# A change to a kernel

A Trainium2 kernel in Tile. Each change is traced through the code before it is run; then its result is given, and at the end why.

## The inputs

The reference program's inputs, by name, type and shape:

~~~text
x: float32 [4, 512, 512]
ctx_2048: float32 [4, 512, 512]
mask_BxS2_bk0: bool [4, 512]
L0_attn_q_w: float32 [512, 512]
L0_attn_q_b: float32 [512]
L0_attn_kv_w: float32 [1024, 512]
L0_attn_kv_b: float32 [1024]
L0_attn_o_w: float32 [512, 512]
L0_xattn_gamma: float32 []
L0_ffn_w_gate: float32 [2048, 512]
L0_ffn_w_up: float32 [2048, 512]
L0_ffn_w_down: float32 [512, 2048]
L1_attn_Wqkv: float32 [512, 1536]
L1_attn_bqkv: float32 [1536]
L1_attn_Wo: float32 [512, 512]
L1_attn_bo: float32 [512]
L1_ffn_gate_up_packed: int32 [2816, 64]
L1_ffn_gate_up_scales: float16 [4, 2816]
L1_ffn_down_packed: int32 [512, 176]
L1_ffn_down_scales: float16 [11, 512]
~~~

## The kernel

This version passes the check below.

~~~python
import math
from contextlib import ExitStack
import numpy as np
import concourse.bass as bass
import concourse.tile as tile
from concourse import mybir
from concourse.masks import make_identity
F32 = mybir.dt.float32
F32R = mybir.dt.float32r
F16 = mybir.dt.float16
BF16 = mybir.dt.bfloat16
I32 = mybir.dt.int32
U8 = mybir.dt.uint8
AF = mybir.ActivationFunctionType
ALU = mybir.AluOpType
AX = mybir.AxisListType
PSUM = bass.MemoryType.PSUM
B, S, D = 4, 512, 512
P = 128
NT = 4
MAGIC = 12582912.0
RSQRT_SEED = float(0x5F3759DF)
O_BUFS, T_BUFS, X_BUFS, W_BUFS = 69, 13, 12, 4
D_NEXT = 7
B_NEXT = 13
F_LOAD = 5
F_SCALED, F_ACT, F_PAIR, F_DOWN = 1, 5, 3, 9
ORDER = "A0 A1 A2 A3 B0 B1 B2 B3 C0 C1 C2 C3 D0 D1 D2 D3 E0 E1 E2 E3 F0 F1 F2 F3"
BESIDE = [("A1", "A3", "C0"), ("A3", "B0", ("B", 0)), ("B0", "B2", "C"), ("C3", "D0", "D"), ("E2", "E2", "F")]
class Pipe:
    def __init__(self):
        self.todo = []
    def later(self, n, fn, *args):
        self.todo.append([n, fn, args])
    def tick(self):
        now, self.todo = self.todo, []
        keep = []
        for e in now:
            e[0] -= 1
            if e[0] > 0:
                keep.append(e)
            else:
                e[1](*e[2])
        self.todo = keep + self.todo
    def drain(self):
        while self.todo:
            self.tick()
            yield
class Net:
    def __init__(self, ctx, tc, args):
        self.tc = tc
        self.nc = tc.nc
        self.a = args
        self.n = 0
        pool = lambda name, **kw: ctx.enter_context(tc.tile_pool(name=name, **kw))
        self.const = pool("const", bufs=1)
        self.op = pool("op", bufs=O_BUFS)
        self.tp = pool("tp", bufs=T_BUFS)
        self.xp = pool("xp", bufs=X_BUFS)
        self.wp_ = pool("wp", bufs=W_BUFS)
        self.small = pool("small", bufs=4)
        self.psum = pool("psum", bufs=8, space=PSUM)
        nc = self.nc
        self.ident = self.c("ident", [P, P])
        make_identity(nc, self.ident)
        self.ident16 = self.c("ident16", [P, P], BF16)
        nc.vector.tensor_copy(self.ident16, self.ident)
        self.ones = self.c("ones", [P, P])
        nc.gpsimd.memset(self.ones, 1.0)
        scratch = lambda name, shape: nc.dram_tensor(name, shape, F32, kind="Internal").ap()
        self.had_scratch = scratch("had_scratch", (2, 2048, 512))
        self.xd = [args["x"]] + [scratch(f"x{i}", (B, S, D)) for i in range(1, 6)] + [args["out"]]
        self.bg = {}
        self.gu, self.dn = {}, []
        self.pre = {}
        self.w1 = {}
        self.mean, self.scale = {}, {}
        self.tern = {name: {} for name in self.TERNARY}
    def uid(self, s):
        self.n += 1
        return f"{s}_{self.n}"
    def sb(self, pool, tag, name, dt, cols):
        return pool.tile([P, 2048 // mybir.dt.size(dt)], dt, tag=tag, name=self.uid(name))[:, :cols]
    def o(self, name, dt=F32, cols=512):
        return self.sb(self.op, "o", name, dt, cols)
    def t(self, name, dt=F32, cols=512):
        return self.sb(self.tp, "t", name, dt, cols)
    def x(self, name):
        return self.sb(self.xp, "x", name, F32, 512)
    def w(self, name, dt=F32):
        return self.sb(self.wp_, "w", name, dt, 512)
    def s(self, tag, cols, bufs=4):
        return self.small.tile([P, cols], F32, tag=tag, bufs=bufs, name=self.uid(tag))
    def c(self, name, shape, dt=F32):
        return self.const.tile(shape, dt, tag=name, name=name)
    def pa(self, name):
        return self.psum.tile([P, 512], F32, tag="p", name=self.uid(name))
    def pb(self, name, dt=F32):
        return self.psum.tile([P, 2048 // mybir.dt.size(dt)], dt, tag="p", name=self.uid(name))
    def split(self, src, name, lo_eng=None, hi_eng=None):
        nc = self.nc
        hi = self.o(name + "h", F32R)
        lo = self.o(name + "l", F32R)
        if hi_eng is None or hi_eng is nc.scalar:
            nc.scalar.copy(hi, src)
        else:
            hi_eng.tensor_copy(hi, src)
        (lo_eng or nc.vector).tensor_tensor(lo, src, hi.bitcast(F32), ALU.subtract)
        return hi, lo
    def mm3(self, out, pairs, start=True):
        nc = self.nc
        n = len(pairs)
        for i, ((lh, ll), (rh, rl)) in enumerate(pairs):
            nc.tensor.matmul(out, lh, rh, start=start and i == 0, stop=False)
            nc.tensor.matmul(out, lh, rl, start=False, stop=False)
            nc.tensor.matmul(out, ll, rh, start=False, stop=i == n - 1)
    @staticmethod
    def cols(pair, c):
        return pair[0][:, c], pair[1][:, c]
    def rsqrt(self, ve, s):
        nc = self.nc
        sh, y, t = s[:, 0:4], s[:, 4:8], s[:, 8:12]
        nc.vector.tensor_scalar(sh.bitcast(I32), ve.bitcast(I32), 1, None, ALU.logical_shift_right)
        nc.vector.tensor_scalar(y.bitcast(I32), sh.bitcast(I32), -1.0, RSQRT_SEED, ALU.mult, ALU.add)
        for _ in range(3):
            nc.vector.tensor_tensor(t, y, y, ALU.mult)
            nc.vector.scalar_tensor_tensor(t, t, -0.5, ve, ALU.mult, ALU.mult)
            nc.vector.scalar_tensor_tensor(y, t, 1.5, y, ALU.add, ALU.mult)
        return y
    def ln_stats(self, y, i, ln):
        nc = self.nc
        nc.vector.bn_stats(ln[:, 8:14], y)
        nc.vector.bn_aggr(ln[:, 2 * i : 2 * i + 2], ln[:, 8:14])
    def ln_tile(self):
        return self.s("ln", 32, 3)
    def ln_rsqrt(self, ln):
        nc = self.nc
        ve = ln[:, 16:20]
        nc.vector.tensor_scalar(ve, ln[:, 0:8].rearrange("p (i two) -> p i two", two=2)[:, :, 1], 1e-5, None, ALU.add)
        self.rsqrt(ve, ln[:, 20:32])
    def finish(self, pipe, ys, ln, phase, b):
        nc = self.nc
        self.ln_rsqrt(ln)
        def norm(i):
            nc.vector.tensor_scalar(ys[i], ys[i], ln[:, 2 * i : 2 * i + 1], ln[:, 24 + i : 25 + i], ALU.subtract, ALU.mult)
        def store(i):
            nc.sync.dma_start(self.xd[phase + 1][b, i * P : (i + 1) * P, :], ys[i])
        for i in range(NT):
            pipe.later(3, norm, i)
            pipe.later(4, store, i)
    def transpose4(self, srcs, j, name):
        pt = self.pb(name)
        for i in range(NT):
            self.nc.tensor.transpose(pt[:, i * P : (i + 1) * P], srcs[i][:, j * P : (j + 1) * P], self.ident)
        return pt
    def load(self, t, ap):
        self.nc.sync.dma_start(t, ap)
        return t
    def load_x(self, phase, b):
        return [self.load(self.x("x"), self.xd[phase][b, i * P : (i + 1) * P, :]) for i in range(NT)]
    def load_pairs(self, pipe, srcs, name, res, lag=3):
        fs = [self.load(self.o(name), ap) for ap in srcs]
        for n, f in enumerate(fs):
            pipe.later(lag + n // 2, lambda f=f: res.append(self.split(f, name, lo_eng=self.nc.gpsimd)))
    def feature_major(self, pipe, x, name, res):
        for k in range(NT):
            pipe.tick()
            pt = self.transpose4(x, k, name)
            pipe.later(1, lambda pt=pt: res.append(self.split(pt, name)))
            yield
    def l0_attn_weights(self):
        nc, a = self.nc, self.a
        self.qkb = self.c("qkb", [P, 12])
        nc.sync.dma_start(self.qkb, a["qkv_b"])
        rows = lambda n: [a[n][k * P : (k + 1) * P, :] for k in range(NT)]
        srcs = [("xT", [a["x_t"][0, k * P : (k + 1) * P, :] for k in range(NT)]), ("wq", rows("qw_t")), ("ow", rows("ow_t")), ("vw", rows("vw")), ("wk", rows("kw_t"))]
        fs = {}
        for n, name in [(k, m) for g in ((0, 1), (2, 3), (4,)) for k in range(NT) for m in g]:
            nm, src = srcs[name]
            fs[nm, n] = self.load(self.o(nm), src[n])
        self.rope_cos = self.load(self.o("rope_cos"), a["rope_cos"])
        self.rope_sin = self.load(self.o("rope_sin"), a["rope_sin"])
        nc.vector.tensor_scalar(self.qkb[:, 0:NT], self.qkb[:, 0:NT], P ** -0.5, None, ALU.mult)
        self.wp = {}
        for i, ((nm, k), f) in enumerate(fs.items()):
            self.wp[nm, k] = self.split(f, nm, lo_eng=nc.vector if i % 3 else nc.gpsimd)
        self.pre["xT", 0] = [self.wp["xT", k] for k in range(NT)]
        self.wqk = [[self.wp[nm, k] for k in range(NT)] for nm in ("wq", "wk")]
    def l0_attn_wvo(self, pipe):
        nc = self.nc
        self.wvo = []
        ow, vw = [[self.wp[nm, k] for k in range(NT)] for nm in ("ow", "vw")]
        for m in range(NT):
            pipe.tick()
            ps = self.pa("wvo")
            self.mm3(ps, [(self.cols(vw[k], slice(m * P, (m + 1) * P)), ow[k]) for k in range(NT)])
            pipe.later(1, lambda ps=ps: self.wvo.append(self.split(ps, "wvo")))
            yield
    def l0_attn_bvo(self):
        nc = self.nc
        ow = [self.wp["ow", k] for k in range(NT)]
        ps = self.pb("bvo")
        for k in range(NT):
            bvb = self.t("bvb", cols=P)
            nc.vector.tensor_scalar(bvb, self.ones, self.qkb[:, 8 + k : 9 + k], None, ALU.mult)
            bp = self.t("bvp", F32R, 256)
            nc.vector.tensor_copy(bp[:, 0:P], bvb)
            nc.vector.tensor_tensor(bp[:, P:256], bvb, bp.bitcast(F32)[:, 0:P], ALU.subtract)
            for n, (l, r) in enumerate(((0, 0), (0, 1), (1, 0))):
                nc.tensor.matmul(ps, bp[:, l * P : l * P + P], ow[k][r], start=k == 0 and n == 0, stop=k == 3 and n == 2)
        self.bvo = self.o("bvo")
        nc.scalar.copy(self.bvo, ps)
        self.wp = {}
    def l0_attn(self, b):
        nc, a = self.nc, self.a
        pipe = Pipe()
        xT = self.pre.pop(("xT", b))
        qk = ([], [])
        def evac(ps, w, m):
            z = self.t("z")
            nc.scalar.activation(z, ps, AF.Identity, bias=self.qkb[:, w * NT + m : w * NT + m + 1], scale=1.0 if w else P ** -0.5)
            sw = self.t("sw")
            nc.sync.dma_start(sw[0:64, :], z[64:128, :])
            nc.sync.dma_start(sw[64:128, :], z[0:64, :])
            def turn():
                nc.vector.tensor_tensor(z, z, self.rope_cos, ALU.mult)
                nc.gpsimd.tensor_tensor(sw, sw, self.rope_sin, ALU.mult)
            def join():
                nc.gpsimd.tensor_tensor(z, z, sw, ALU.add)
                qk[w].append(self.split(z, "qk"))
            pipe.later(2, turn)
            pipe.later(3, join)
        for w in range(2):
            for m in range(NT):
                pipe.tick()
                ps = self.pa("qk")
                self.mm3(ps, [(self.cols(self.wqk[w][k], slice(m * P, (m + 1) * P)), xT[k]) for k in range(NT)])
                pipe.later(1, evac, ps, w, m)
                yield
            if b == 0 and w == 0:
                yield from self.l0_attn_wvo(pipe)
        if b + 1 < B:
            self.load_pairs(pipe, [a["x_t"][b + 1, k * P : (k + 1) * P, :] for k in range(NT)], "xT", self.pre.setdefault(("xT", b + 1), []))
        v = []
        for i in range(NT):
            pipe.tick()
            ps = self.pa("v")
            self.mm3(ps, [(self.cols(xT[k], slice(i * P, (i + 1) * P)), self.wvo[k]) for k in range(NT)])
            pipe.later(1, lambda ps=ps: v.append(self.split(ps, "v")))
            yield
        x = self.load_x(0, b)
        yield from pipe.drain()
        if b == 0:
            self.l0_attn_bvo()
        yield "next"
        q, k = qk
        sm = self.s("asm", 12)
        es = []
        def soft(ps, i):
            nc.vector.tensor_reduce(sm[:, i : i + 1], ps, AX.X, ALU.max, negate=True)
            e = self.o("ae")
            nc.scalar.activation(e, ps, AF.Exp, bias=sm[:, i : i + 1], accum_out=sm[:, 4 + i : 5 + i])
            es.append(e)
        for i in range(NT):
            pipe.tick()
            ps = self.pa("as")
            self.mm3(ps, [(self.cols(q[m], slice(i * P, (i + 1) * P)), k[m]) for m in range(NT)])
            nc.gpsimd.tensor_tensor(x[i], x[i], self.bvo, ALU.add)
            pipe.later(1, soft, ps, i)
            yield
        yield from pipe.drain()
        nc.vector.reciprocal(sm[:, 8:12], sm[:, 4:8])
        pT = []
        yield from self.feature_major(pipe, es, "ap", pT)
        yield from pipe.drain()
        yield from self.value_rows(pipe, pT, v, x, sm[:, 8:12], 0, b)
    def value_rows(self, pipe, pT, v, x, r, phase, b):
        nc = self.nc
        ln = self.ln_tile()
        def add(ps, i):
            nc.vector.scalar_tensor_tensor(x[i], ps, r[:, i : i + 1], x[i], ALU.mult, ALU.add)
            self.ln_stats(x[i], i, ln)
        for i in range(NT):
            pipe.tick()
            ps = self.pa("pv")
            self.mm3(ps, [(self.cols(pT[j], slice(i * P, (i + 1) * P)), v[j]) for j in range(NT)])
            pipe.later(1, add, ps, i)
            yield
        yield from pipe.drain()
        self.finish(pipe, x, ln, phase, b)
        yield from pipe.drain()
    def l0_xattn_ctx(self, b):
        nc, a = self.nc, self.a
        k = []
        pipe = Pipe()
        def pair(f):
            k.append(self.split(f, "k", lo_eng=nc.gpsimd))
        for n in range(NT):
            pipe.tick()
            pipe.later(3, pair, self.load(self.t("kf"), a["ctx"][b, n * P : (n + 1) * P, :]))
            yield
            yield
        yield from pipe.drain()
        cT = [self.load(self.o("cT"), a["ctx_t"][b, k * P : (k + 1) * P, :]) for k in range(NT)]
        self.pre["ctx", b] = k, cT
    def l0_xattn(self, b):
        nc = self.nc
        pipe = Pipe()
        x = self.load_x(1, b)
        yield from self.bg["B", b]
        k, cT = self.pre.pop(("ctx", b))
        ln = self.ln_tile()
        us = {}
        def scaled(n):
            hi, lo = self.o("qh", F32R), self.o("ql", F32R)
            nc.scalar.activation(hi, x[n], AF.Copy, scale=0.125)
            nc.vector.scalar_tensor_tensor(lo, x[n], 0.125, hi.bitcast(F32), ALU.mult, ALU.subtract)
            us[n] = hi, lo
        def soft(ps, sm, h, i, es):
            nc.vector.tensor_reduce(sm[:, h : h + 1], ps, AX.X, ALU.max, negate=True)
            e = self.o("be")
            nc.scalar.activation(e, ps, AF.Exp, bias=sm[:, h : h + 1], accum_out=sm[:, 2 + h : 3 + h])
            es[h].append(e)
        def norm(sm, es, i):
            nc.vector.reciprocal(sm[:, 4:6], sm[:, 2:4])
            for h in range(2):
                nc.gpsimd.tensor_scalar(es[h][i], es[h][i], sm[:, 4 + h : 5 + h], 1.0, ALU.mult, ALU.mult)
        def turn(n, es, j, po):
            pTs = []
            for h in range(2):
                pt = self.transpose4(es[h], j, "bT")
                pT = self.t("bpT")
                (nc.scalar.copy if h == 0 or j % 2 else nc.vector.tensor_copy)(pT, pt)
                pTs.append(pT)
            pipe.later(1, out, n, j, po, pTs)
        def out(n, j, po, pTs):
            if j == 0:
                po.append(self.pb("bo"))
            for h in range(2):
                c = n * P + h * 64
                nc.tensor.matmul(po[0][h * 64 : h * 64 + 64, :], cT[j][:, c : c + 64], pTs[h], start=j == 0, stop=j == NT - 1)
            if j == NT - 1:
                pipe.later(1, add, n, po[0])
        def add(n, ps):
            nc.vector.scalar_tensor_tensor(x[n], ps, self.gamma, x[n], ALU.mult, ALU.add)
            self.ln_stats(x[n], n, ln)
        scaled(0)
        yield
        scaled(1)
        yield
        for n in range(NT):
            u, es, po = us.pop(n), [[], []], []
            for i in range(NT):
                pipe.tick()
                if (n, i) == (0, 2) and b + 1 < B:
                    self.bg["B", b + 1] = self.l0_xattn_ctx(b + 1)
                if b + 1 < B and ("B", b + 1) in self.bg:
                    next(self.bg["B", b + 1], None)
                if i == 0 and n + 2 < NT:
                    scaled(n + 2)
                sm = self.s("bsm", 6, 8)
                ps = [self.pa("bs") for h in range(2)]
                for m, (l, r) in enumerate(((0, 0), (1, 0), (0, 1))):
                    for h in range(2):
                        q = slice(h * 64, h * 64 + 64)
                        nc.tensor.matmul(ps[h], u[l][q, i * P : (i + 1) * P], k[n][r][q, :], start=m == 0, stop=m == 2)
                for h in range(2):
                    pipe.later(1, soft, ps[h], sm, h, i, es)
                pipe.later(1, norm, sm, es, i)
                pipe.later(6, turn, n, es, i, po)
                yield "next" if 4 * n + i == B_NEXT else None
        yield from pipe.drain()
        self.finish(pipe, x, ln, 1, b)
        yield from pipe.drain()
    TERNARY = ("wg_t", "wu_t", "wd_t")
    def ternary_chunks(self, name):
        w = self.a[name]
        return [(k, c, w[k * P : (k + 1) * P, c * 512 : (c + 1) * 512]) for c in range(w.shape[1] // 512) for k in range(w.shape[0] // P)]
    def l0_ffn_scales(self):
        nc = self.nc
        self.had = self.c("had", [P, P], F32R)
        self.had16 = self.load(self.c("had16", [P, P]), self.a["had16"])
        f = self.w("had")
        nc.gpsimd.dma_start(f[:, 0:P], self.a["had"])
        pipe = Pipe()
        pipe.later(3, nc.vector.tensor_copy, self.had, f[:, 0:P])
        for name in self.TERNARY:
            chunks = self.ternary_chunks(name)
            part = self.c(name + "_abs", [P, len(chunks)])
            def absum(f, n):
                nc.vector.tensor_reduce(part[:, n : n + 1], f, AX.X, ALU.add, apply_absolute_value=True)
            for n, (k, c, ap) in enumerate(chunks):
                pipe.tick()
                pipe.later(1, absum, self.load(self.w("tw"), ap), n)
                yield
            yield from pipe.drain()
            m = self.c(name + "_mean", [P, 4])
            nc.vector.tensor_reduce(m[:, 2:3], part, AX.X, ALU.add)
            yield
            ps = self.pb("tot")
            nc.tensor.matmul(ps[:, 0:1], self.ones, m[:, 2:3], start=True, stop=True)
            yield
            nc.vector.tensor_scalar(m[:, 0:1], ps[:, 0:1], 1.0 / (len(chunks) * P * 512), 1e-5, ALU.mult, ALU.max)
            nc.vector.reciprocal(m[:, 1:2], m[:, 0:1])
            self.mean[name], self.scale[name] = m[:, 0:1], m[:, 1:2]
    def l0_ffn_weights(self):
        nc = self.nc
        yield from self.bg["C0"]
        pipe = Pipe()
        order = [("wg_t", x) for x in self.ternary_chunks("wg_t")]
        up = [("wu_t", x) for x in self.ternary_chunks("wu_t")]
        order = [e for c in range(4) for e in order[4 * c : 4 * c + 4] + up[4 * c : 4 * c + 4]]
        order += [("wd_t", x) for x in self.ternary_chunks("wd_t")]
        cur = []
        def quant(name, k, c, f):
            nc.vector.tensor_scalar(f, f, self.scale[name], MAGIC, ALU.mult, ALU.add)
            nc.vector.tensor_scalar(f, f, MAGIC + 1.0, MAGIC - 1.0, ALU.min, ALU.max)
            pipe.later(1, put, name, k, c, f)
        def put(name, k, c, f):
            if not cur:
                cur.append(self.o("tb", BF16, 1024))
            o = cur[0][:, 0:512] if len(cur) == 1 else cur[0][:, 512:1024]
            cur.append(o)
            nc.scalar.activation(o, f, AF.Copy, bias=-MAGIC)
            self.tern[name][k, c] = o
            if len(cur) == 3:
                cur.clear()
        for name, (k, c, ap) in order:
            pipe.tick()
            pipe.later(1, quant, name, k, c, self.load(self.w("tw"), ap))
            yield
        yield from pipe.drain()
    def l0_ffn(self, b):
        nc = self.nc
        pipe = Pipe()
        x = self.load_x(2, b)
        self.need("C", lambda: "wd_t" in self.scale)
        yield
        yield
        cm = self.s("cm", 40, 2)
        am, a1, sc, cs, f2 = (cm[:, 4 * n : 4 * n + 4] for n in range(5))
        for i in range(NT):
            nc.vector.tensor_reduce(am[:, i : i + 1], x[i], AX.X, ALU.max, apply_absolute_value=True)
            if i % 2:
                yield
        nc.gpsimd.tensor_scalar(a1, am, 1e-5, 1.0 / 128.0, ALU.max, ALU.mult)
        nc.vector.reciprocal(sc, a1)
        nc.vector.tensor_scalar(cs, a1, self.mean["wu_t"], 1.0 / math.sqrt(2048.0), ALU.mult, ALU.mult)
        dgs = self.t("dg")
        for i in range(NT):
            nc.vector.tensor_scalar(dgs[:, i * P : (i + 1) * P], self.ident, a1[:, i : i + 1], None, ALU.mult)
        qs = []
        for i in range(NT):
            f = self.t("qf")
            nc.vector.tensor_scalar(f, x[i], sc[:, i : i + 1], MAGIC, ALU.mult, ALU.add)
            q = self.t("q", BF16, 512)
            nc.vector.tensor_scalar(q, f, MAGIC, 127.0, ALU.subtract, ALU.min)
            qs.append(q)
            if i % 2:
                yield
        ps = self.pb("arow")
        nc.tensor.matmul(ps, self.ones, dgs, start=True, stop=True)
        arow = self.o("arow")
        nc.scalar.activation(arow, ps, AF.Copy, scale=self.mean["wg_t"])
        yield
        qT = []
        for k in range(0, NT, 2):
            pt = self.pb("qT", BF16)
            for kk in range(2):
                for i in range(NT):
                    nc.tensor.transpose(pt[:, kk * 512 + i * P : kk * 512 + (i + 1) * P], qs[i][:, (k + kk) * P : (k + kk + 1) * P], self.ident16)
            q = self.o("qT", BF16, 1024)
            nc.scalar.copy(q, pt)
            qT += [q[:, 0:512], q[:, 512:1024]]
            yield
        scratch = self.had_scratch[b % 2]
        def gate(o, pg, pu):
            g = self.t("g")
            nc.vector.tensor_tensor(g, pg, arow, ALU.mult)
            nc.scalar.activation(g, g, AF.Silu)
            pipe.later(2, up, o, pu, g)
        def up(o, pu, g):
            nc.vector.tensor_tensor(g, pu, g, ALU.mult)
            hi, lo = self.t("hh", F32R), self.t("hl", F32R)
            nc.scalar.copy(hi, g)
            nc.gpsimd.tensor_tensor(lo, g, hi.bitcast(F32), ALU.subtract)
            pipe.later(2, had, o, hi, lo)
        def had(o, hi, lo):
            ph = self.pb("ph")
            nc.tensor.matmul(ph, self.had, hi, start=True, stop=False)
            nc.tensor.matmul(ph, self.had, lo, start=False, stop=True)
            pipe.later(1, keep, o, ph)
        def keep(o, ph):
            w = self.t("hw")
            nc.scalar.copy(w, ph)
            pipe.later(2, lambda: nc.sync.dma_start(scratch[o * P : (o + 1) * P, :], w))
        tern = self.tern
        for o in range(16):
            pipe.tick()
            c, m = o // 4, slice((o % 4) * P, (o % 4) * P + P)
            self.need("C", lambda: (3, c) in tern["wu_t"])
            pg, pu = self.pa("pg"), self.pa("pu")
            for k in range(NT):
                nc.tensor.matmul(pg, tern["wg_t"][k, c][:, m], qT[k], start=k == 0, stop=k == NT - 1)
            for k in range(NT):
                nc.tensor.matmul(pu, tern["wu_t"][k, c][:, m], qT[k], start=k == 0, stop=k == NT - 1)
            pipe.later(1, gate, o, pg, pu)
            yield "next" if o == 6 else None
        yield from pipe.drain()
        z = [self.load(self.o("z"), scratch.rearrange("(i c b) t -> c i b t", i=16, c=16)[c]) for c in range(16)]
        ln = self.ln_tile()
        yield
        yield
        q2T = {}
        def amax(am, i, g, ps, fs):
            nc.vector.tensor_reduce(am[:, g : g + 1], ps, AX.X, ALU.max, apply_absolute_value=True)
            f = self.o("q2f")
            nc.scalar.copy(f, ps)
            fs.append(f)
        def scales(am, i, fs):
            a2, s2 = am[:, 4:5], am[:, 5:6]
            nc.vector.tensor_reduce(a2, am[:, 0:4], AX.X, ALU.max)
            nc.vector.tensor_scalar(a2, a2, cs[:, i : i + 1], None, ALU.mult)
            nc.vector.tensor_scalar(a2, a2, 1e-5, 1.0 / 128.0, ALU.max, ALU.mult)
            nc.vector.reciprocal(s2, a2)
            nc.vector.tensor_scalar(s2, s2, cs[:, i : i + 1], None, ALU.mult)
            nc.gpsimd.tensor_scalar(f2[:, i : i + 1], a2, self.mean["wd_t"], None, ALU.mult)
            for half in range(2):
                pipe.later(1 + half, quant, i, half, fs, s2)
        def quant(i, half, fs, s2):
            q = self.t("q2", BF16, 1024)
            for g in range(2):
                f = fs[half * 2 + g]
                (nc.gpsimd if half else nc.vector).tensor_scalar(f, f, s2, MAGIC, ALU.mult, ALU.add)
                nc.vector.tensor_scalar(q[:, g * 512 : g * 512 + 512], f, MAGIC, 127.0, ALU.subtract, ALU.min)
            pipe.later(2, turn, i, half, q)
        def turn(i, half, q):
            pt = self.pb("q2T", BF16)
            for c in range(8):
                nc.tensor.transpose(pt[:, c * P : (c + 1) * P], q[:, c * P : (c + 1) * P], self.ident16)
            pipe.later(1, flip, i, half, pt)
        def flip(i, half, pt):
            q = self.o("q2T", BF16, 1024)
            nc.scalar.copy(q, pt)
            q2T[i, half] = q
            if half:
                pipe.later(2, down, i)
        def down(i):
            ps = self.pb("dn")
            for c in range(16):
                nc.tensor.matmul(ps, q2T[i, c // 8][:, (c % 8) * P : (c % 8) * P + P], tern["wd_t"][c, 0], start=c == 0, stop=c == 15)
            pipe.later(1, add, i, ps)
        def add(i, ps):
            nc.vector.scalar_tensor_tensor(x[i], ps, f2[:, i : i + 1], x[i], ALU.mult, ALU.add)
            self.ln_stats(x[i], i, ln)
        self.need("C", lambda: (15, 0) in tern["wd_t"])
        for i in range(NT):
            am2, fs = self.s("am2", 6), []
            for g in range(4):
                pipe.tick()
                ps = self.pb("had2")
                for c in range(4):
                    nc.tensor.matmul(ps[:, c * P : (c + 1) * P], z[g * 4 + c][:, i * P : (i + 1) * P], self.had16, start=True, stop=True)
                pipe.later(1, amax, am2, i, g, ps, fs)
                yield
            pipe.later(2, scales, am2, i, fs)
        yield "next"
        yield from pipe.drain()
        self.finish(pipe, x, ln, 2, b)
        yield from pipe.drain()
    def l1_attn_weights(self):
        nc, a = self.nc, self.a
        b1 = self.load(self.c("b1", [P, 16]), a["bqkv"])
        nc.vector.tensor_scalar(b1[:, 12:16], b1[:, 0:NT], 32.0 ** -0.5, None, ALU.mult)
        self.b1 = b1
        self.thr = self.load(self.c("thr", [P, 8]), a["thr"])
        self.m10k = self.c("m10k", [P, 1])
        nc.gpsimd.memset(self.m10k, -10000.0)
        self.negm = self.c("negm", [P, P], BF16)
        nc.gpsimd.memset(self.negm, -1e30)
        nc.gpsimd.affine_select(self.negm, self.negm, pattern=[[1, P]], compare_op=ALU.is_gt, fill=0.0, base=0, channel_multiplier=-1)
        f = self.w("after")
        nc.gpsimd.memset(f[:, 0:P], 1.0)
        nc.gpsimd.affine_select(f[:, 0:P], f[:, 0:P], pattern=[[-1, P]], compare_op=ALU.is_gt, fill=0.0, base=0, channel_multiplier=1)
        self.after = self.c("after", [P, P], F32R)
        nc.scalar.copy(self.after, f[:, 0:P])
        self.onesr = self.c("onesr", [P, P], F32R)
        nc.vector.tensor_copy(self.onesr, self.ones)
        pipe = Pipe()
        order = [(c, k, a["wqkv"][k * P : (k + 1) * P, c * 512 : (c + 1) * 512]) for c in (0, 1, 2) for k in range(NT)]
        order += [(3, k, a["wo"][k * P : (k + 1) * P, :]) for k in range(NT)]
        def put(c, k, f):
            self.w1[k, c] = self.split(f, "w1", lo_eng=nc.vector)
        for c, k, ap in order:
            pipe.tick()
            pipe.later(1, put, c, k, self.load(self.w("w1"), ap))
            yield
        yield from pipe.drain()
        ps = self.pb("bo1")
        for k in range(NT):
            bvb = self.t("bvb", cols=P)
            nc.vector.tensor_scalar(bvb, self.ones, b1[:, 8 + k : 9 + k], None, ALU.mult)
            bp = self.t("bvp", F32R, 256)
            nc.vector.tensor_copy(bp[:, 0:P], bvb)
            nc.vector.tensor_tensor(bp[:, P:256], bvb, bp.bitcast(F32)[:, 0:P], ALU.subtract)
            for n, (l, r) in enumerate(((0, 0), (0, 1), (1, 0))):
                nc.tensor.matmul(ps, bp[:, l * P : l * P + P], self.w1[k, 3][r], start=k == 0 and n == 0, stop=k == 3 and n == 2)
        self.bo1 = self.load(self.o("bo1"), a["bo"].to_broadcast([P, 512]))
        yield
        yield
        nc.vector.tensor_tensor(self.bo1, ps, self.bo1, ALU.add)
        self.w1["done"] = True
    def l1_attn(self, b):
        nc = self.nc
        pipe = Pipe()
        x = self.load_x(3, b)
        yield
        yield
        yield
        xT = []
        yield from self.feature_major(pipe, x, "dx", xT)
        self.need("D", lambda: (3, 2) in self.w1)
        st = {}
        def project(w, m):
            ps = self.pa("dq")
            self.mm3(ps, [(self.cols(self.w1[k, w], slice(m * P, (m + 1) * P)), xT[k]) for k in range(NT)])
            pipe.later(1, pair, w, m, ps)
        def pair(w, m, ps):
            f = self.t("dqf")
            if w == 0:
                nc.scalar.activation(f, ps, AF.Identity, bias=self.b1[:, 12 + m : 13 + m], scale=32.0 ** -0.5)
            else:
                nc.scalar.activation(f, ps, AF.Identity, bias=self.b1[:, NT + m : NT + m + 1])
            hi, lo = self.t("dqh", F32R), self.t("dql", F32R)
            nc.scalar.copy(hi, f)
            nc.gpsimd.tensor_tensor(lo, f, hi.bitcast(F32), ALU.subtract)
            pipe.later(1, stack, w, m, hi, lo)
        def stack(w, m, hi, lo):
            for h in range(4):
                k3 = self.o("stk")
                for r, src in enumerate((hi, lo, hi) if w == 0 else (hi, hi, lo)):
                    (nc.gpsimd if r == 2 else nc.sync).dma_start(k3[r * 32 : r * 32 + 32, :], src[h * 32 : h * 32 + 32, :].bitcast(F32))
                st[w, m * 4 + h] = k3[0:96, :].bitcast(F32R)
        v, vp = [], []
        def values(ps):
            f, hi, lo = self.o("dv"), self.o("dvh", F32R), self.o("dvl", F32R)
            nc.scalar.copy(f, ps)
            nc.scalar.copy(hi, f)
            nc.vector.tensor_tensor(lo, f, hi.bitcast(F32), ALU.subtract)
            v.append(f)
            vp.append((hi, lo))
        yield from pipe.drain()
        for w in range(2):
            pipe.tick()
            project(w, 0)
            yield
        for i in range(NT):
            pipe.tick()
            ps = self.pa("dv")
            self.mm3(ps, [(self.cols(xT[k], slice(i * P, (i + 1) * P)), self.w1[k, 2]) for k in range(NT)])
            pipe.later(1, values, ps)
            yield
        self.need("D", lambda: "done" in self.w1)
        dm = self.s("dm", 256, 2)
        nm, den, em, rd = (dm[:, 64 * n : 64 * n + 64] for n in range(4))
        oT, cur, suf, half = [], [], {}, []
        def later_sum(i):
            ps = self.pb("suf")
            todo = [(self.after, vp[i][0]), (self.after, vp[i][1])]
            for j in range(i + 1, NT):
                todo += [(self.onesr, vp[j][0]), (self.onesr, vp[j][1])]
            for n, (l, r) in enumerate(todo):
                nc.tensor.matmul(ps, l, r, start=n == 0, stop=n == len(todo) - 1)
            pipe.later(1, keep_sum, i, ps)
        def keep_sum(i, ps):
            suf[i] = self.o("suf")
            nc.scalar.copy(suf[i], ps)
        def scores(hh):
            q3, k3 = st.pop((0, hh)), st.pop((1, hh))
            p01, p2, p3 = self.pa("ds"), self.pa("ds"), self.pa("ds")
            place = ((p01, 0), (p01, 256), (p2, 0), (p3, 0))
            for i, (ps, o) in enumerate(place):
                w = o + P * (i + 1)
                nc.tensor.matmul(ps[:, w - P : w], self.ident16, self.negm, start=i != 1, stop=False, skip_group_check=True)
            tiles = []
            for i, (ps, o) in enumerate(place):
                w = max(256, P * (i + 1))
                nc.tensor.matmul(ps[:, o : o + w], q3[:, i * P : (i + 1) * P], k3[:, 0:w], start=False, stop=True, skip_group_check=True)
                tiles.append(ps[:, o : o + P * (i + 1)])
            pipe.later(1, soft, hh, tiles)
        def soft(hh, tiles):
            n4 = nm[:, hh * 4 : hh * 4 + 4]
            e02, e1, e3 = self.t("de"), self.t("de"), self.t("de")
            es = [e02[:, 0:P], e1[:, 0 : 2 * P], e02[:, P:512], e3]
            for i in range(NT):
                ps = tiles[i]
                nc.vector.tensor_reduce(n4[:, i : i + 1], ps, AX.X, ALU.max, negate=True)
                nc.vector.tensor_tensor(n4[:, i : i + 1], n4[:, i : i + 1], self.thr[:, i : i + 1], ALU.min)
                nc.scalar.activation(es[i], ps, AF.Exp, bias=n4[:, i : i + 1], accum_out=den[:, hh * 4 + i : hh * 4 + i + 1])
            pipe.later(1, turn, hh, es)
        def turn(hh, es):
            for n, js in enumerate(((0,), (1, 3), (2,))):
                pt, o = half.pop() if n == 2 and hh % 2 else (self.pb("dT"), 0)
                at = []
                for j in js:
                    for i in range(j, NT):
                        nc.tensor.transpose(pt[:, o + (i - j) * P : o + (i - j + 1) * P], es[i][:, j * P : (j + 1) * P], self.ident)
                    at.append((hh, j, o))
                    o += (NT - j) * P
                if o < 512:
                    half.append((pt, o))
                    continue
                if n == 2:
                    at.append((hh - 1, 2, 0))
                f = self.o("dpT")
                (nc.vector.tensor_copy if n == 1 else nc.scalar.copy)(f, pt)
                for hj, j, o in at:
                    cur.append((j, hj, f[:, o : o + (NT - j) * P]))
            if hh % 4 == 3:
                pipe.later(1, values_out, cur[:])
                cur.clear()
        def values_out(cur):
            po = self.pb("do")
            for j, hj, p in sorted(cur, key=lambda c: c[:2]):
                h = hj % 4
                nc.tensor.matmul(po[h * 32 : h * 32 + 32, j * P :], v[j][:, hj * 32 : hj * 32 + 32], p, start=j == 0, stop=j == NT - 1)
            pipe.later(1, keep_out, po)
        def keep_out(po):
            f = self.o("doT")
            nc.scalar.copy(f, po)
            oT.append(f)
        for hh in range(16):
            pipe.tick()
            if hh % 4 < 2 and hh < 12:
                project(hh % 4, hh // 4 + 1)
            if hh < 4:
                later_sum(hh)
            scores(hh)
            yield "next" if hh == D_NEXT else None
        yield from pipe.drain()
        by_tile = lambda t: t.rearrange("p (h i) -> p i h", i=4)
        nc.scalar.activation(em, nm, AF.Exp, bias=self.m10k)
        cnt = self.thr[:, 4:8].unsqueeze(2).to_broadcast([P, 4, 16])
        nc.gpsimd.tensor_tensor(by_tile(rd), by_tile(em), cnt, ALU.mult)
        nc.gpsimd.tensor_tensor(rd, den, rd, ALU.add)
        nc.vector.reciprocal(rd, rd)
        os = []
        hv = lambda t: t.rearrange("p (h d) -> p h d", h=16)
        wide = lambda t, i: by_tile(t)[:, i, :].unsqueeze(2).to_broadcast([P, 16, 32])
        def merge(i, pt):
            o = self.o("do")
            nc.vector.tensor_tensor(o, pt, suf[i], ALU.add)
            nc.vector.tensor_tensor(hv(o), hv(o), wide(rd, i), ALU.mult)
            os.append(o)
        for i in range(NT):
            pipe.tick()
            nc.gpsimd.tensor_tensor(hv(suf[i]), hv(suf[i]), wide(em, i), ALU.mult)
            pipe.later(3, merge, i, self.transpose4(oT, i, "dto"))
            yield
        yield from pipe.drain()
        for i in range(NT):
            nc.gpsimd.tensor_tensor(x[i], x[i], self.bo1, ALU.add)
        oF = []
        yield from self.feature_major(pipe, os, "dF", oF)
        yield from pipe.drain()
        ln = self.ln_tile()
        def add(ps, i):
            nc.vector.tensor_tensor(x[i], ps, x[i], ALU.add)
            self.ln_stats(x[i], i, ln)
        for i in range(NT):
            pipe.tick()
            ps = self.pa("dy")
            self.mm3(ps, [(self.cols(oF[k], slice(i * P, (i + 1) * P)), self.w1[k, 3]) for k in range(NT)])
            pipe.later(1, add, ps, i)
            yield
        yield from pipe.drain()
        self.finish(pipe, x, ln, 3, b)
        yield from pipe.drain()
    def l1_xattn_weights(self):
        nc = self.nc
        self.row0 = self.c("row0", [P, P], BF16)
        nc.gpsimd.memset(self.row0, 0.0)
        nc.gpsimd.memset(self.row0[0:1, :], 1.0)
    def l1_xattn(self, b):
        nc, a = self.nc, self.a
        pipe = Pipe()
        x = self.load_x(4, b)
        mk = self.t("mk", U8, 512)
        nc.sync.dma_start(mk, a["mask"][b : b + 1, :].to_broadcast([P, 512]))
        cT, cn, xT = [], [], []
        rows = lambda n: [a[n][b, k * P : (k + 1) * P, :] for k in range(NT)]
        self.load_pairs(pipe, rows("ctx_t"), "ecT", cT)
        yield
        em = self.s("em", 20, 2)
        valid = em[:, 16:17]
        pipe.tick()
        yield
        pen = self.t("pen", BF16, 512)
        nc.vector.tensor_scalar(pen, mk, 1.0, 1e30, ALU.subtract, ALU.mult)
        nc.vector.tensor_reduce(valid, mk, AX.X, ALU.max)
        yield from self.feature_major(pipe, x, "ex", xT)
        yield from pipe.drain()
        self.load_pairs(pipe, rows("ctx"), "ecn", cn)
        es = []
        scale = 512.0 ** -0.5
        def soft(ps, i):
            nc.vector.tensor_reduce(em[:, i : i + 1], ps, AX.X, ALU.max, negate=True)
            nc.vector.tensor_scalar(em[:, i : i + 1], em[:, i : i + 1], scale, None, ALU.mult)
            e = self.o("ee")
            nc.scalar.activation(e, ps, AF.Exp, bias=em[:, i : i + 1], scale=scale, accum_out=em[:, 4 + i : 5 + i])
            es.append(e)
        for i in range(NT):
            pipe.tick()
            ps = self.pa("es")
            nc.tensor.matmul(ps, self.row0, pen, start=True, stop=False)
            self.mm3(ps, [(self.cols(xT[k], slice(i * P, (i + 1) * P)), cT[k]) for k in range(NT)], start=False)
            pipe.later(3, soft, ps, i)
            yield
        yield "next"
        yield from pipe.drain()
        nc.vector.reciprocal(em[:, 8:12], em[:, 4:8])
        nc.vector.tensor_scalar(em[:, 8:12], em[:, 8:12], valid, None, ALU.mult)
        pT = []
        yield from self.feature_major(pipe, es, "ep", pT)
        yield from pipe.drain()
        yield from self.value_rows(pipe, pT, cn, x, em[:, 8:12], 4, b)
    def l1_ffn_weights(self):
        nc, a = self.nc, self.a
        pipe = Pipe()
        i4 = self.load(self.c("i4", [P, 3], I32), a["i4"])
        sh4, msk4, c6 = i4[:, 0:1], i4[:, 1:2], i4[:, 2:3]
        gs = self.load(self.c("gs16", [P, 88], F16), a["gu_s"])
        self.gs = self.c("gs", [P, 88])
        pipe.later(F_LOAD, nc.vector.tensor_copy, self.gs, gs)
        def bits(w):
            nc.vector.tensor_scalar(w, w, sh4, c6, ALU.logical_shift_left, ALU.arith_shift_right)
            nc.vector.tensor_scalar(w, w, msk4, None, ALU.bitwise_and)
            return w.bitcast(F32)
        def codes(i, u, w):
            self.gu[i, u] = self.o("gu", F32R)
            nc.vector.tensor_scalar(self.gu[i, u], bits(w), 2.0 ** 126, None, ALU.mult)
        def down(w, sc):
            f = bits(w)
            nc.vector.scalar_tensor_tensor(f, f, 2.0 ** 126, sc, ALU.mult, ALU.mult)
            self.dn.append(self.split(f, "p4", lo_eng=nc.gpsimd))
        for i in range(11):
            for u in range(2):
                pipe.tick()
                pipe.later(F_LOAD, codes, i, u, self.load(self.w("p4", I32), a["gu_p"][i, u]))
                yield
            pipe.tick()
            sc = self.load(self.t("p4s", F16), a["dn_s"][i : i + 1, :].to_broadcast([P, 512]))
            pipe.later(F_LOAD, down, self.load(self.w("p4", I32), a["dn_p"][i]), sc)
            yield
        yield from pipe.drain()
    def l1_ffn(self, b):
        nc = self.nc
        pipe = Pipe()
        x = self.load_x(5, b)
        yield
        yield
        xT = []
        yield from self.feature_major(pipe, x, "fx", xT)
        yield from pipe.drain()
        acc, y, hs = [], {}, {}
        def scaled(i, u, g, ps):
            s = self.gs[:, (i * 2 + u) * 4 + g : (i * 2 + u) * 4 + g + 1]
            if g == 0:
                y[u] = self.t("fg")
                nc.scalar.activation(y[u], ps, AF.Copy, scale=s)
            elif g == 3 and u == 0:
                y2 = self.t("fg2")
                nc.scalar.activation(y2, ps, AF.Copy, scale=s)
                y[u, 2] = y2
            else:
                nc.vector.scalar_tensor_tensor(y[u], ps, s, y[u], ALU.mult, ALU.add)
            if g == 3:
                o = y.pop(u)
                if (u, 2) in y:
                    nc.gpsimd.tensor_tensor(o, o, y.pop((u, 2)), ALU.add)
                pipe.later(F_ACT, *((up, i, o) if u else (gate, o)))
        def gate(o):
            nc.scalar.activation(o, o, AF.Silu)
            y["gate"] = o
        def up(i, o):
            nc.vector.tensor_tensor(o, o, y.pop("gate"), ALU.mult)
            pipe.later(F_PAIR, pair, i, o)
        def pair(i, o):
            hi, lo = self.t("fhh", F32R), self.t("fhl", F32R)
            nc.scalar.copy(hi, o)
            nc.gpsimd.tensor_tensor(lo, o, hi.bitcast(F32), ALU.subtract)
            for t in range(NT):
                pipe.later(F_DOWN + 2 * t, down, i, t, (hi, lo))
        def down(i, t, h):
            if len(acc) <= t:
                acc.append(self.pb("facc"))
            c = slice(t * P, (t + 1) * P)
            for n, (l, r) in enumerate(((0, 0), (0, 1), (1, 0))):
                nc.tensor.matmul(acc[t], h[l][:, c], self.dn[i][r], start=i == 0 and n == 0, stop=i == 10 and n == 2)
        for i in range(11):
            self.need("F", lambda: len(self.dn) > min(10, i + 1))
            for u in range(2):
                for g in range(4):
                    pipe.tick()
                    ps = self.pa("fg")
                    for n in range(2):
                        nc.tensor.matmul(ps, self.gu[i, u][:, g * P : (g + 1) * P], xT[g][n], start=n == 0, stop=n == 1)
                    pipe.later(F_SCALED, scaled, i, u, g, ps)
                    yield
        yield "next"
        x = self.load_x(5, b)
        yield from pipe.drain()
        fm = self.s("fm", 24, 2)
        ss, ve = fm[:, 0:4], fm[:, 4:8]
        for i in range(NT):
            sq = self.t("fsq")
            nc.scalar.activation(sq, acc[i], AF.Square, accum_out=ss[:, i : i + 1])
            if i % 2:
                yield
        nc.vector.tensor_scalar(ve, ss, 1.0 / 512.0, 1e-6, ALU.mult, ALU.add)
        r = self.rsqrt(ve, fm[:, 8:20])
        ln = self.ln_tile()
        for i in range(NT):
            nc.vector.scalar_tensor_tensor(x[i], acc[i], r[:, i : i + 1], x[i], ALU.mult, ALU.add)
            self.ln_stats(x[i], i, ln)
            if i % 2:
                yield
        self.finish(pipe, x, ln, 5, b)
        yield from pipe.drain()
    def need(self, key, ready):
        while not ready():
            if next(self.bg[key], "end") == "end":
                assert ready(), key
def lanes(order, task, step):
    todo = [(e.strip("+!"), e[0] == "+", max(1, e.count("!"))) for e in order]
    plain = [name for name, _, _ in todo]
    live, done = {}, set()
    n, said = 0, 9
    while todo or live:
        if todo and len(live) < 2:
            name, soon, times = todo[0]
            before = chr(ord(name[0]) - 1) + name[1]
            if (before in done or before not in plain) and (said >= times or not live or soon):
                todo.pop(0)
                live[name] = task(name)
                last = name
                n, said = n + 1, 0
        for name, g in list(live.items()):
            word = next(g, "end")
            if word == "end":
                live.pop(name)
                done.add(name)
            elif word == "next" and name == last:
                said += 1
        step(n)
def body(tc, args, phases=range(6)):
    with ExitStack() as ctx:
        net = Net(ctx, tc, args)
        net.gamma = net.load(net.c("gamma", [P, 1]), args["gamma"].to_broadcast([P, 1]))
        if 0 in phases:
            net.l0_attn_weights()
        net.l1_xattn_weights()
        net.bg = {("B", 0): net.l0_xattn_ctx(0), "C0": net.l0_ffn_scales(), "C": net.l0_ffn_weights(), "D": net.l1_attn_weights(), "F": net.l1_ffn_weights()}
        f = [net.l0_attn, net.l0_xattn, net.l0_ffn, net.l1_attn, net.l1_xattn, net.l1_ffn]
        plain = ORDER.replace("+", "").replace("!", "").split()
        order = ORDER.split() if len(phases) == 6 else ["ABCDEF"[p] + str(b) for p in phases for b in range(B)]
        def step(n):
            if len(phases) == 6:
                for first, last, key in BESIDE:
                    if plain.index(first) < n <= plain.index(last) + 1:
                        next(net.bg[key], None)
        def start(name):
            return f["ABCDEF".index(name[0])](int(name[1]))
        lanes(order, start, step)
def layout(inp):
    f = {k: np.asarray(v) for k, v in inp.items()}
    d = {}
    half = 64
    inv = (np.float32(1.0) / np.float32(10000.0) ** (np.arange(half, dtype=np.float32) / np.float32(half))).astype(np.float32)
    fr = np.arange(S, dtype=np.float32)[:, None] * inv[None, :]
    cos, sin = np.cos(fr).astype(np.float32).T, np.sin(fr).astype(np.float32).T
    c2, s2 = np.concatenate([cos, cos], 0), np.concatenate([-sin, sin], 0)
    d["rope_cos"], d["rope_sin"] = c2, s2
    d["x"] = f["x"]
    d["x_t"] = f["x"].transpose(0, 2, 1)
    d["qw_t"] = f["L0_attn_q_w"].T
    d["kw_t"] = f["L0_attn_kv_w"][:512].T
    d["vw"] = f["L0_attn_kv_w"][512:]
    d["ow_t"] = f["L0_attn_o_w"].T
    d["qkv_b"] = np.concatenate([f["L0_attn_q_b"].reshape(4, P).T, f["L0_attn_kv_b"].reshape(8, P).T], 1)
    d["gamma"] = f["L0_xattn_gamma"].reshape(1, 1)
    d["ctx"] = f["ctx_2048"]
    d["ctx_t"] = f["ctx_2048"].transpose(0, 2, 1)
    d["wg_t"] = f["L0_ffn_w_gate"].T
    d["wu_t"] = f["L0_ffn_w_up"].T
    d["wd_t"] = f["L0_ffn_w_down"].T.reshape(16, 16, 8, 512).transpose(1, 0, 2, 3).reshape(2048, 512)
    h2 = np.array([[1, 1], [1, -1]], np.float32)
    h16 = np.kron(np.kron(h2, h2), np.kron(h2, h2))
    d["had"] = np.kron(h16, np.kron(h2, np.kron(h2, h2)))
    d["had16"] = np.kron(h16, np.eye(8, dtype=np.float32))
    d["wqkv"] = f["L1_attn_Wqkv"]
    d["bqkv"] = np.concatenate([f["L1_attn_bqkv"].reshape(12, P).T, np.zeros((P, 4), np.float32)], 1)
    d["wo"] = f["L1_attn_Wo"]
    d["bo"] = f["L1_attn_bo"].reshape(1, 512)
    t = np.arange(512)
    thr = np.where(t < 511, 10000.0, 3e38).astype(np.float32).reshape(4, P).T
    d["thr"] = np.concatenate([thr, (511 - t).astype(np.float32).reshape(4, P).T], 1)
    d["mask"] = f["mask_BxS2_bk0"]
    d["gu_p"] = np.repeat(f["L1_ffn_gate_up_packed"].T, 8, 0).reshape(4, P, 2, 11, P).transpose(3, 2, 1, 0, 4).reshape(11, 2, P, 512)
    d["dn_p"] = np.repeat(f["L1_ffn_down_packed"].T, 8, 0).reshape(11, P, 512)
    d["gu_s"] = f["L1_ffn_gate_up_scales"].reshape(4, 2, 11, P).transpose(3, 2, 1, 0).reshape(P, 88)
    d["dn_s"] = f["L1_ffn_down_scales"]
    i4 = np.zeros((P, 3), np.int32)
    i4[:, 0] = 28 - 4 * (np.arange(P) % 8)
    i4[:, 1] = np.uint32(0x81C00000).view(np.int32)
    i4[:, 2] = 6
    d["i4"] = i4
    return {k: np.ascontiguousarray(v) for k, v in d.items()}
def kernel(**inputs):
    import concourse.bacc as _bacc
    from concourse.bass_utils import run_bass_kernel_spmd as _run
    nc = _bacc.Bacc("TRN2", target_bir_lowering=False, num_devices=1)
    arrays = layout(inputs)
    args = {k: nc.dram_tensor(f"in_{k}", v.shape, mybir.dt.from_np(v.dtype), kind="ExternalInput").ap() for k, v in arrays.items()}
    args["out"] = nc.dram_tensor("out_0_dram", (B, S, D), F32, kind="ExternalOutput").ap()
    with tile.TileContext(nc) as tc:
        body(tc, args)
    r = _run(nc, [{f"in_{k}": v for k, v in arrays.items()}], core_ids=[0])
    return r.results[0]["out_0_dram"]
~~~

## The check

Each version is built for the chip and then run in the instruction-level simulator with its race detector on. The run must end, and the outputs must be finite and agree with the reference within bounds. A version can fail by a data race, a semaphore race, a deadlock, NaN or inf, wrong values, a read of memory that it has not written, or a refusal by the build. The simulator fills memory that was never written with NaN and refuses most reads of bytes that still belong to an earlier tile. Tile gives a tile its slot at its first write; tiles of one tag take their slots in the order in which the code first writes them, while other ready work may be reordered; a deadlock over slots is found when the kernel is built.

## Change 1, to the kernel above

~~~diff
--- before.py
+++ after.py
@@ -26,7 +26,7 @@
 F_LOAD = 5
 F_SCALED, F_ACT, F_PAIR, F_DOWN = 1, 5, 3, 9
 ORDER = "A0 A1 A2 A3 B0 B1 B2 B3 C0 C1 C2 C3 D0 D1 D2 D3 E0 E1 E2 E3 F0 F1 F2 F3"
-BESIDE = [("A1", "A3", "C0"), ("A3", "B0", ("B", 0)), ("B0", "B2", "C"), ("C3", "D0", "D"), ("E2", "E2", "F")]
+BESIDE = [("A1", "A3", "C0"), ("A3", "B0", ("B", 0)), ("B0", "B2", "C"), ("C3", "D0", "D"), ("E0", "E2", "F")]
 class Pipe:
     def __init__(self):
         self.todo = []
~~~

### Trace

1. One hunk. In `BESIDE`, the entry for `"F"` changes from `("E2", "E2", "F")` to `("E0", "E2", "F")`. It moves where `l1_ffn_weights` is interleaved: tags `w` (4 slots), `t` (13) and `o` (69). No shape, index, bank or operand changes.

2. The window. `step` advances the generator when `plain.index(first) < n <= plain.index(last) + 1`. E0 is index 16 and E2 is 18. Formerly only n = 19 qualified; now n = 17, 18 and 19 do.

3. Lengths in rounds. `l1_attn`: 3 + 4 + 1 + 2 + 4 + 16 + 4 + 4 + 3 + 4 + 1 + 4 + 1 + 4 yields, 56 with the end, "next" at yield 22. `l1_xattn`: 2 + 4 + 1 + 4 + 1 + 3 + 4 + 1 + 4 + 1 + 4 yields, 30 with the end, "next" at yield 12. `l0_ffn` comes to 67, "next" at 16. A task starts once the latest has said next and a lane is free. With C0 at 0: C2 67, C3 83, D0 134, D1 156, D2 190, D3 212, E0 246, E1 268, E2 280, E3 298.

4. Old window: rounds 280 to 297, 18 advances. A load at advance s reaches `codes` or `down` at s + 5. `codes` makes one `o` tile and `down` makes two (`split`), so four come every three advances. After 18, i = 0..3 are complete and one more code tile exists: 17 tiles. `need("F", ...)` in F0 draws the rest.

5. New window: rounds 246 to 297, 52 advances. The generator has 33 yields plus a drain of 5. All 22 `gu` tiles and 22 `dn` halves are written by advance 38, round 283: 44 `o` slots. Their readers sit in `l1_ffn(0..3)`, whose x comes from `self.xd[5]`, stored by E. None is released during E, which leaves 69 - 44 = 25 slots.

6. Does the overlap with D3 overflow? At E0's start D3 has finished its heads and holds w1 column 3 (8), `bo1` (1), `suf` (4) and `doT` (4). At round 256: D3 about 18, E0 8 `ecT` + 8 `ex` + 8 `ecn` + 1 `ee` = 25, F 8. The sum is 51, inside 69. This place closes.

7. Does E1 alone overflow? At round 278 E1 has 25 plus two raw `ecn` loads, and F has 37: 64. This closes too.

8. E1 beside E2, with E2 = E1 + 12. E1's `feature_major(pipe, es, "ep", pT)` occupies rounds 283..286, with splits at 284..287. E2's `feature_major(pipe, x, "ex", xT)` occupies rounds 282..285, with splits at 283..286; its `cT` pairs are split at 283 and 284. By round 286 E1 has written three `ep` pairs and E2 is writing its fourth `ex` pair.

9. Count at that write. E1: `ecn` 8 and `ep` 6. E2: `ecT` 8 and `ex` 8. That is 30 without `ee` or any raw load, against 25; with F, 74 against 69.

10. Could reordering free some? E1's `cn` is read only by `value_rows`, each of whose groups needs all four `pT` pairs. The fourth pair is first written at round 287, later in tag order. E2's `cT` and `xT` are read by the `es` groups; each runs over all four k, so it needs the fourth `ex` pair, the one that wants the slot. The two pairs k = 0 and 1 cannot be released before the last group either. F's 44 wait on F0..F3, which wait on E's stores. DMA or engine timing cannot break this.

11. Does the old kernel meet the same point? At round 286 F has made s = 7, two tiles, so about 32 plus a few `ee`: far below 69. The count agrees with a passing base.

12. Other tags. `w` has four slots with loads outstanding five advances, but `w` tiles are released by `codes` and `down`, which depend on loads and on `o` slots; the fifth load waits on an earlier release only. `p4s` in `t` takes at most two at once. The data dependencies keep their readers and writers; `self.gu` and `self.dn` are filled before F asks.

13. Forecast: no race or unwritten read shows. The risk certain on every schedule is slot exhaustion in `o` during E1 and E2, a closed wait over slots, found when the kernel is built. The round numbers may be off by one or two, yet an excess of five slots leaves room for that.

Verdict before the run: it deadlocks (chance of passing: 5 in 100).

### Result

The version deadlocked.

~~~text
DeadlockException: Deadlock detected!
Tile em_3744_15399 (needed by I-15416, InstTensorReduce from kernel.py::800) is waiting for a slot of tag 'em' of pool 'small' (bufs=2); all of that tag's slots are held by em_3579_14772, em_3659_15049.
Tile x_3789_15628 (needed by I-15629, InstDMACopy from kernel.py::157) is waiting for a slot of tag 'x' of pool 'xp' (bufs=12); all of that tag's slots are held by x_3566_14729, x_3567_14731, x_3568_14733, x_3569_14735, x_3647_15020, x_3648_15022, x_3649_15024, x_3650_15026, x_3733_15377, x_3734_15379, x_3735_15381, x_3736_15383.
Tile exl_3689_15137 (needed by I-15139, InstTensorTensor from kernel.py::108) is waiting for a slot of tag 'o' of pool 'op' (bufs=69); all of that tag's slots are held by ecTh_3666_15077, ecTh_3668_15081, ecTh_3678_15110, ecTh_3680_15114, ecTl_3667_15078, ecTl_3669_15082, ecTl_3679_15111, ecTl_3681_15115, ecnh_3628_14947, ecnh_3630_14951, ecnh_3636_14978, ecnh_3638_14982, ecnl_3629_14948, ecnl_3631_14952, ecnl_3637_14979, ecnl_3639_14983, eph_3675_15101, eph_3685_15127, epl_3676_15102, epl_3686_15128, exh_3670_15085, exh_3682_15118, exh_3688_15136, exl_3671_15086, exl_3683_15119, gu_3465_14288 [cut]
Tile es_3711_15236 (needed by I-15237, InstMatmult from kernel.py::815) is waiting for a slot of tag 'p' of pool 'psum' (bufs=8); all of that tag's slots are held by ep_3687_15131, ep_3693_15149, es_3702_15170, es_3705_15198, ex_3684_15122, ex_3690_15140, pv_3704_15185, pv_3706_15215.
If the tiles on a line above must be live at the same time, raise bufs= for their tag or give some of them another tag.
  line 1026, in kernel: with tile.TileContext(nc) as tc:
~~~

## Trying a fix

Steps 8 to 10 found the shortage in tag `o`; by the message `exl_3689`, the low half of E2's third `ex` pair, waits on tag `o`, `bufs=69`, while `ecn`, `ep`, `ecT` and `ex` hold 25 listed slots. The printed list is cut after `gu_3465`. A repair can stop F's 44 slots filling before E1 meets E2.

~~~diff
--- before.py
+++ after.py
@@ -27,5 +27,5 @@
 F_SCALED, F_ACT, F_PAIR, F_DOWN = 1, 5, 3, 9
 ORDER = "A0 A1 A2 A3 B0 B1 B2 B3 C0 C1 C2 C3 D0 D1 D2 D3 E0 E1 E2 E3 F0 F1 F2 F3"
-BESIDE = [("A1", "A3", "C0"), ("A3", "B0", ("B", 0)), ("B0", "B2", "C"), ("C3", "D0", "D"), ("E0", "E2", "F")]
+BESIDE = [("A1", "A3", "C0"), ("A3", "B0", ("B", 0)), ("B0", "B2", "C"), ("C3", "D0", "D"), ("E0", "E0", "F")]
 class Pipe:
     def __init__(self):
~~~

The early start beside E0 stays, but only `n == 17` advances F: about 22 rounds, 17 loads processed, 22 `o` tiles. E1 beside E2 needs about 34, so 56 of 69 are taken. `need("F", ...)` draws the rest during F0, after E3's tiles have gone. The risks are the D3 overlap, about 56 with raw loads, and loads left waiting in `w` and `t` across E1 to E3; the base already pauses in that state for a shorter time. Chance of passing: 89 in 100.

The patched version passed the check.

The pass confirms that the start of F beside E0 can stay once the window closes there; the patched version was not run on a chip. The patch cures the fault for the check by bounding the parked tiles. By hand count it makes 22 advances instead of 52, and gives up the weight preparation beside E1 and E2. The counts of 56 slots in the forecast, for E1 beside E2 and for the D3 overlap, remain estimates. Steps 8 to 10 found the shortage but not the waiting tile: that it is the low half of the third `ex` pair comes from the message.

## Why change 1 failed

By the check's text, the tiles of one tag are first written, and so take their slots, in the order in which the code writes them. A slot returns only after the last access to its tile. Tiles parked for `l1_ffn` therefore count in full against whatever E1 and E2 need together. In the first kernel the window `("E2", "E2", "F")` kept the count low: about two weight tiles existed when E2 wrote its third and fourth `ex` pairs, about 17 when E3 started, and `need` drew the rest during F0.

On a chip. The build stops while the instructions are being ordered, so no program exists and nothing reaches a chip.

The trace in hindsight. The forecast was right. Steps 5, 8 and 9 decided it. Step 10 is false in "the fourth `ex` pair, the one that wants the slot": the message names the low half of the third pair, with two `ep` pairs written. The window, the 52 and 38 advances, and the 17 tiles of the old window recount correctly. The result fits the round numbers that step 13 doubted: the 25 printed activation holders leave 44 of the 69 slots, which equals the whole count of weight tiles. The list is cut, so only `gu_3465` of them is shown. The patched version keeps the start at E0 and passes, which agrees with step 6 that the overlap with D3 has room.

To carry over. When a change makes tiles be written earlier, count those that stay held until their last reader has run. Add what else is live in the same tag at that point, and compare the sum with `bufs`. A sum above `bufs` deadlocks only where no holder can be released before the waiting tile is written; otherwise the write just waits.
